# A change to a kernel

A Trainium2 kernel in raw Bass. Each change is traced through the code before it is run; then its result is given, and at the end why.

## The inputs

From the reference program:

~~~python
kernel_name = 'mk_gnn_resnorm_d1_gnn_r16_6e1e0a'
~~~

The reference program's inputs, by name, type and shape:

~~~text
x: float32 [3125, 128]
src: int32 [103125]
dst: int32 [103125]
L0_gnn_Wq1: float32 [128, 512]
L0_gnn_bq1: float32 [512]
L0_gnn_Wk1: float32 [128, 512]
L0_gnn_bk1: float32 [512]
L0_gnn_Wv1: float32 [128, 512]
L0_gnn_bv1: float32 [512]
L0_gnn_Ws1: float32 [128, 512]
L0_gnn_bs1: float32 [512]
L0_gnn_Wq2: float32 [512, 256]
L0_gnn_bq2: float32 [256]
L0_gnn_Wk2: float32 [512, 256]
L0_gnn_bk2: float32 [256]
L0_gnn_Wv2: float32 [512, 256]
L0_gnn_bv2: float32 [256]
L0_gnn_Ws2: float32 [512, 128]
L0_gnn_bs2: float32 [128]
~~~

## The kernel

This version passes the check below. Parts that the changes do not touch are left out, as marked.

~~~python
import math
from contextlib import ExitStack
import concourse.bass as bass
import concourse.mybir as mybir
F32 = mybir.dt.float32
F16 = mybir.dt.float16
BF16 = mybir.dt.bfloat16
I32 = mybir.dt.int32
ALU = mybir.AluOpType
ACT = mybir.ActivationFunctionType
AX = mybir.AxisListType
N = 3125
# ... lines 13 to 39 left out
WD = 6
CB = 150
CA = -(-N // CB)
ROWS = WD * CA
# ... lines 44 to 48 left out
WG = 5
NWP = WG * C
SLOTS = KW * C
# ... lines 52 to 60 left out
LOG_SPLIT = ((0, 112), (112, ROWS))
# ... lines 62 to 66 left out
SCALE = float(C) ** -0.5
# ... lines 68 to 76 left out
def wait(eng, sem, value):
    if not (isinstance(value, int) and value <= 0):
        eng.wait_ge(sem, value)
# ... lines 80 to 90 left out
        ident = sb("ident", [C, C])
        s_seen = ctx.enter_context(nc.semaphore("wait_seen"))
        h_max = sb("h_max", [C, H1, NT, 1])
        with ExitStack() as lay:
            def sb1(name, shape, dt=F32):
                return lay.enter_context(nc.sbuf_tensor(name, shape, dt))
            K_room = sb1("KT1", [C, H1 * 2 * N], F16)
            layer1 = {
                "featT": sb1("xT", [C, 1, N]),
                "K_room": K_room,
                "KT": K_room[:, :].rearrange("c (h a n) -> c h a n", h=H1, a=2),
                "V": sb1("V1", [C, NT, H1, 2, C], F16),
                "v_back": sb1("v_back1", [C, H1 * C]),
                "Wq": sb1("Wq1_sb", [C, 1, H1 * C]),
                "Ws": sb1("Ws1_sb", [C, 1, H1 * C]),
                "bq": sb1("bq1_sb", [C, H1]),
                "bs": sb1("bs1_sb", [TP, H1 * C]),
            }
            done = mask_and_projections(nc, x, src, dst, Wk1, bk1, Wv1, bv1, Wq1, bq1, Ws1, bs1,
                                        ident, layer1, mask_dram)
            attention(nc, 1, H1, 1, layer1, mask_dram, ident, s_seen, done, hT_dram=hT_dram, h_max=h_max)
        with ExitStack() as lay:
            def sb2(name, shape, dt=F32):
                return lay.enter_context(nc.sbuf_tensor(name, shape, dt))
            layer2 = {
                "featT": sb2("hT", [C, H1, N]),
                "KT": sb2("KT2", [C, H2, 2, N], F16),
                "V": sb2("V2", [C, NT, H2, 2, C], F16),
                "v_back": sb2("v_back2", [C, H2 * C]),
                "Wq": sb2("Wq2_sb", [C, H1, H2 * C]),
                "Ws": sb2("Ws2_sb", [C, H1, C]),
                "bq": sb2("bq2_sb", [C, H2]),
            }
            xres = sb2("xres", [TP, NT, C])
            stats = sb2("stats", [TP, NT, 6])
            projections2(nc, x, bs2, xres, Wk2, bk2, Wv2, bv2, Wq2, bq2, Ws2, layer2, hT_dram, h_max, ident)
            attention(nc, 2, H2, H1, layer2, mask_dram, ident, s_seen, xres=xres, y=xres, stats=stats, out=out)
class Scales:
    def __init__(self, nc, sb, sem, layer, H, KC, W, v_row, bias_cols, v_back, abs_w, up, bank, ident):
        self.nc, self.H, self.KC, self.W = nc, H, KC, W
        self.v_row, self.cols = v_row, bias_cols
        self.v_back, self.abs_w, self.bank, self.ident = v_back, abs_w, bank, ident
        self.top = sb(f"feature_max{layer}", [C, KC])
        self.top_b = sb(f"feature_max_b{layer}", [C, KC, C])
        self.abs_rows = sb(f"bias_rows{layer}", [C, 3, H * C])
        self.up = up
        names = ("abs_weights", "feature_bounds", "bounds_summed", "ratio", "root", "scales", "scale_columns", "scaled")
        (self.s_abs, self.s_top, self.s_bound, self.s_ratio, self.s_root, self.s_up, self.s_colp, self.s_scaled) = (
            sem(f"{n}_ready{layer}") for n in names)
    def magnitudes(self, act):
        for i in range(3):
            act.activation(self.abs_w[:, i, :, :], self.W[i][:, :, :], ACT.Abs).then_inc(self.s_abs, 1)
            act.activation(self.abs_rows[:, i, :], self.v_row[:, :] if i == 2 else self.abs_rows[:, i, :], ACT.Abs).then_inc(self.s_abs, 1)
    def root(self, act):
        act.wait_ge(self.s_ratio, 1)
        act.activation(self.up[:, 0, :], self.up[:, 0, :], ACT.Sqrt).then_inc(self.s_root, 1)
    def bounds(self, pe):
        pe.wait_ge(self.s_abs, 6)
        pe.wait_ge(self.s_top, 1)
        for i in range(3):
            for k in range(self.KC):
                last = pe.matmul(self.bank[i][:, 0:self.H * C], self.top_b[:, k, :], self.abs_w[:, i, k, :],
                                 start=k == 0, stop=k == self.KC - 1)
            last.then_inc(self.s_bound, 1)
    def columns(self, pe):
        pe.wait_ge(self.s_up, 1)
        for i in range(2):
            for h in range(self.H):
                n = i * self.H + h
                last = pe.matmul(self.bank[4][:, n:n + 1], self.up[0:1, i, h * C:(h + 1) * C], self.ident[0:1, 0:1],
                                 start=True, stop=True)
        last.then_inc(self.s_colp, 1)
    def largest(self, dve, link, features):
        link(dve.tensor_reduce(self.top[:, :], features, AX.XY, ALU.max, apply_absolute_value=True))
        dve.tensor_copy(self.top_b[:, :, :], self.top[:, :].unsqueeze(2).broadcast_to([C, self.KC, C])
                        ).then_inc(self.s_top, 1)
    def power(self, dve, link, to, of):
        link(dve.tensor_scalar(to.bitcast(I32), of.bitcast(I32), EXPONENT, None, ALU.bitwise_and))
    def inverse(self, dve, link, to, of, sem=None):
        link(dve.tensor_scalar(to.bitcast(I32), of.bitcast(I32), -1, INVERSE, ALU.mult, ALU.add), sem)
# ... lines 171 to 176 stand in the diff
        for i in range(3):
            dve.wait_ge(self.s_bound, i + 1)
            ins = dve.scalar_tensor_tensor(bound[:, i, :], self.bank[i][:, 0:H * C], TINY, bound[:, i, :], ALU.max, ALU.add)
        link(ins)
        self.power(dve, link, up[:, 0, :], bound[:, 0, :])
        self.inverse(dve, link, up[:, 0, :], up[:, 0, :])
        dve.tensor_tensor(up[:, 0, :], bound[:, 1, :], up[:, 0, :], ALU.mult).then_inc(self.s_ratio, 1)
        self.power(dve, link, self.v_back[:, :], bound[:, 2, :])
        self.inverse(dve, link, up[:, 2, :], self.v_back[:, :])
        dve.tensor_scalar(self.v_back[:, :], self.v_back[:, :], 1.0 / (V_UP * P_UP), None, ALU.mult)
        link(dve.tensor_scalar(up[:, 2, :], up[:, 2, :], V_UP, None, ALU.mult))
    def scale_weights(self, dve, link):
        up, H = self.up, self.H
# ... lines 190 to 200 stand in the diff
        for i in range(2):
            b = self.cols[i]
            dve.tensor_tensor(b[:, :], b[:, :], self.bank[4][:, i * H:(i + 1) * H], ALU.mult).then_inc(self.s_scaled, 1)
        self.wait_scaled(dve)
    def wait_weights(self, eng):
        eng.wait_ge(self.s_scaled, 2)
    def wait_rows(self, eng):
        eng.wait_ge(self.s_scaled, 4)
    def wait_scaled(self, eng):
        eng.wait_ge(self.s_scaled, 6)
def mask_and_projections(nc, x, src, dst, Wk, bk, Wv, bv, Wq, bq, Ws, bs,
                         ident, L, mask_dram):
    xT, KT, V = L["featT"], L["KT"], L["V"]
    with ExitStack() as ctx:
        def sb(name, shape, dt=F32):
            return ctx.enter_context(nc.sbuf_tensor(name, shape, dt))
        def sem(name):
            return ctx.enter_context(nc.semaphore(name))
        Wk_sb, Wv_sb = sb("Wk1_sb", [C, 1, H1 * C]), sb("Wv1_sb", [C, 1, H1 * C])
        bk_sb, bv_sb = sb("bk1_sb", [C, H1]), sb("bv1_sb", [C, H1 * C])
        abs_w = sb("abs_w1", [C, 3, 1, H1 * C])
        k_room = L["K_room"][:, :].bitcast(F32)
        xres = k_room[0:TP, 0:NT * C].rearrange("p (t c) -> p t c", c=C)
        up_at = (H1 - 1) * N
        up = k_room[:, up_at:up_at + 3 * H1 * C].rearrange("c (i n) -> c i n", i=3)
        minus = sb("minus_ident", [C, C], F16)
        hot = sb("hot", [C, HOTS, PAIR * WB * KW * (ROWS + CB)], BF16)
        rel = sb("rel", [C, 2, NWP * KW, 2], F16)
        row_iota, col_iota = sb("row_iota", [C, ROWS], F16), sb("col_iota", [C, CB], F16)
        log = sb("log", [ROWS, LOGS, WB * CB])
        zeros = sb("zeros", [1, 512], BF16)
        pick = sb("pick", [96, C], BF16)
        bias_parts = sb("bias_parts", [96, H1 * C], BF16)
        bias_at = up_at + 3 * H1 * C
        bias_left = k_room[0:96, bias_at:bias_at + H1 * C]
        bias_high = [k_room[0:96, bias_at + (2 + i) * 256:bias_at + (3 + i) * 256].bitcast(BF16) for i in range(2, 4)]
        tiny = sb("tiny", [ROWS, 1])
        last_i, last = sb("last_i", [CP, CG], I32), sb("last", [CP, CG])
        first_dst = sb("first_dst", [CP, NWP], F16)
        ones, ones_f = sb("ones", [CP, 1], BF16), sb("ones_f", [C, 1])
        window_dst = sb("window_dst", [C, WG])
        chunk_f, skip = sb("chunk_f", [C, WG]), sb("skip_in_chunk", [C, WG])
        chunk_i, start_i = sb("chunk_i", [C, WG], I32), sb("start_i", [C, WG], I32)
        inside, many = sb("inside", [C, 1]), sb("many", [1, 1], I32)
        def late(t0, n, dt):
            return V[:, t0:t0 + n, :, :, :].rearrange("p t h a c -> p (t h a c)").bitcast(dt)
        below = V[0:CP, 0:7, :, :, :].rearrange("p t h a c -> p (t h a c)").bitcast(BF16)[:, 0:CG * NWP
                                                                   ].rearrange("p (g w) -> p g w", g=CG)
        got = [late(10, 3, I32)[:, 0:WG * SLOTS], late(13, 3, I32)[:, 0:WG * SLOTS]]
        digit = late(16, 3, F32)[:, 0:WG * SLOTS]
        row_v, col_v = late(19, 3, F32)[:, 0:WG * SLOTS], late(22, 3, F32)[:, 0:WG * SLOTS]
        probe = late(7, 2, I32)[:, 0:WG * CE]
        lower = late(0, 2, F32)[:, 0:WG * CE]
        valid = late(3, 3, F32)[:, 0:WG * SLOTS]
        ends_i = hot[0:CP, 1, 0:4 * CG * CE].bitcast(I32).rearrange("p (a n) -> p a n", a=2)
        ends_f = ends_i.bitcast(F32)
        high = hot[0:CP, 2, 0:2 * CG * CE].bitcast(F32)
        listed = rel[:, :, :, :].rearrange("e a n b -> e (a n b)").bitcast(F32)
        row_of, col_of = listed[0:CE, 0:NCH], listed[0:CE, NCH:2 * NCH]
        batch_iota = abs_w[0:CE, 0, 0, 0:WB * ROWS // 2].bitcast(F16)
        base = abs_w[0:CE, 1, 0, 0:NBAT]
        hot_flat = hot[0:CE, :, :].rearrange("e r n -> e (r n)")
        SH = WB * ROWS + CB
        slow_rows = [hot_flat[:, i * SH:i * SH + WB * ROWS] for i in range(2 * SLOW)]
        slow_cols = [hot_flat[:, i * SH + WB * ROWS:(i + 1) * SH] for i in range(2 * SLOW)]
        banks = ctx.enter_context(nc.psum_tensor("mask_banks", [C, 8, 512], F32))
        bank = [banks[:, i, :] for i in range(8)]
        s_last = sem("chunk_ends_loaded")
        s_x, s_wk, s_bias, s_late = (sem(n) for n in ("x_loaded", "weights_loaded", "bias_loaded", "late_loaded"))
        s_ident0, s_ident, s_minus, s_const = (sem(n) for n in ("ident_zeroed", "ident_ready", "minus_ready", "const_ready"))
        s_dve = sem("dve_chain")
        s_xtp, s_xt = sem("xT_in_psum"), sem("xT_ready")
        s_below, s_chunkp, s_chunk = sem("chunks_below_ready"), sem("chunks_counted"), sem("first_chunk_ready")
        s_probe = [sem(f"probe{n}_loaded") for n in range(WG)]
        s_start = sem("start_ready")
        s_got = [[sem(f"window_{end}{n}_loaded") for n in range(WG)] for end in ("dst", "src")]
        s_list, s_lp = sem("edge_values_ready"), sem("edge_values_in_psum")
        s_rel = [sem("row_values_ready"), sem("column_values_ready")]
        s_in, s_inp, s_many = sem("inside_ready"), sem("inside_in_psum"), sem("many_ready")
        s_hot, s_cnt, s_log = sem("hot_ready"), sem("count_in_psum"), sem("logarithm_ready")
        s_stored = [sem(f"mask_stored{i}") for i in range(LOGS)]
        s_pad = sem("value_pad_cleared")
        s_part, s_parts = sem("bias_part_chain"), sem("bias_parts_ready")
        s_up, s_hi = sem("unit_in_psum"), sem("unit_hi_ready")
# ... lines 285 to 289 left out
        scales = Scales(nc, sb, sem, 1, H1, 1, (Wk_sb, L["Wq"], Wv_sb), bv_sb,
                        (bk_sb, L["bq"]), L["v_back"], abs_w, up, [bank[5], bank[6], bank[7], None, bank[6]], ident)
# ... lines 292 to 297 left out
        HALF = PAIR * WB * KW * ROWS
# ... lines 299 to 308 left out
        def row_hot(b, n):
            at = (b % PAIR * WB * KW + n) * ROWS
# ... lines 311 to 314 left out
        def counts(u):
            return banks[0:ROWS, BANKS_PER * u:BANKS_PER * (u + 1), 0:PER_BANK * CB]
# ... lines 317 to 334 left out
        with nc.Block() as block:
            @block.sync
            def _(sp):
# ... lines 338 to 347 left out
                for i, b in enumerate((bk, bq)):
                    sp.dma_start(scales.abs_rows[:, i, :], b.partition_broadcast(C)).then_inc(s_rows, 16)
# ... lines 350 to 365 left out
            def _(act):
# ... lines 367 to 374 left out
                def unit(m, part):
                    psum, *to = unit_parts(m)
                    act.wait_ge((s_up, s_lowp)[part], m + 1)
# ... lines 378 to 380 left out
                    if kind == "K":
                        h = t // NP
                        if h == H1 - 1:
                            act.wait_ge(s_parts, 6)
# ... lines 385 to 395 left out
                scales.magnitudes(act)
                act.wait_ge(s_const, 5)
                for b in range(NBAT):
                    if b in LISTS_AT:
                        column_values(LISTS_AT.index(b) + 1)
                    if b == ROOT_AT:
                        scales.root(act)
                    if b == KV_FROM:
                        scales.wait_scaled(act)
                    logarithm(b)
                    if b in unit_of:
                        unit(unit_of[b], 0)
                    if low_of(b) is not None:
                        unit(low_of(b), 1)
                act.wait_ge(s_late, 32)
                act.wait_ge(s_many, 1)
                is_many = act.value_load(many[0:1, 0:1], min_val=0, max_val=1)
                with act.If(is_many > 0):
                    for i in range(LOGS):
                        act.wait_ge(s_stored[i], LOG_STORED * len(range(i, NBAT, LOGS)))
                    for which, ends in enumerate((dst, src)):
                        act.dma_start(ends_i[:, which, :], ends.rearrange("(p n) -> p n", p=CP)).then_inc(s_ends, 16)
                    stores = mask_dram.rearrange("(n w j) (a b) -> n (j a) w b", w=WB, j=WD, b=CB)
                    def general_store(b, u):
                        act.wait_ge(s_gcnt, b + 1)
                        act.activation(log[:, u, :].rearrange("p (a b) -> p a b", a=BANKS_PER), counts(u), ACT.Ln,
                                       bias=tiny[:, 0:1], scale=math.e).then_inc(s_glog, 1)
                        act.wait_ge(s_glog, b + (PAIRS + 1))
                        for r0, r1 in LOG_SPLIT:
                            act.dma_start(stores[bass.ds(b, 1), r0:r1, :, :].rearrange("n p w b -> (n p) w b"),
                                          log[r0:r1, u, :].rearrange("p (w b) -> p w b", b=CB)).then_inc(s_gstored, 16)
                        act.wait_ge(s_gstored, b * LOG_STORED + LOG_STORED)
                    general_store(0, 0)
                    with act.Fori(0, NBAT // PAIRS) as i:
                        for u in range(PAIRS):
                            general_store(PAIRS * i + (u + 1), (u + 1) % PAIRS)
            @block.gpsimd
            def _(pool):
                pool.iota(first_dst[:, :], [[WD, NWP]], base=-int(MID), channel_multiplier=0,
                          allow_small_or_imprecise_dtypes=True).then_inc(s_const, 1)
                pool.memset(ones[:, :], 1.0).then_inc(s_const, 1)
                pool.iota(window_dst[:, :], [[WD * C, WG]], base=0, channel_multiplier=WD,
                          allow_small_or_imprecise_dtypes=True).then_inc(s_const, 1)
                pool.memset(ident[:, :], 0.0).then_inc(s_ident0, 1)
                pool.wait_ge(s_ident0, 1)
                pool.affine_select(out=ident[:, :], in_=ident[:, :], compare_op=ALU.not_equal, fill=1.0, base=0,
                                   pattern=[[-1, C]], channel_multiplier=1).then_inc(s_ident, 1)
                pool.memset(ones_f[:, :], 1.0).then_inc(s_const, 1)
                pool.memset(tiny[:, :], NO_COUNT).then_inc(s_const, 1)
                pool.iota(row_iota[:, :], [[1, ROWS]], base=0, channel_multiplier=0,
                          allow_small_or_imprecise_dtypes=True).then_inc(s_const, 1)
                pool.iota(col_iota[:, :], [[1, CB]], base=0, channel_multiplier=0,
                          allow_small_or_imprecise_dtypes=True).then_inc(s_const, 1)
                pool.wait_ge(s_chunk, 1)
                def load_probe(n):
                    pool.indirect_dma_start(probe[:, n * CE:(n + 1) * CE], None, dst.rearrange("(c e) -> c e", e=CE),
                                            bass.IndirectOffsetOnAxis(ap=chunk_i[:, n:n + 1], axis=0)).then_inc(s_probe[n], 16)
                def load_slots(n):
                    for which, ends in enumerate((dst, src)):
                        pool.indirect_dma_start(got[which][:, n * SLOTS:(n + 1) * SLOTS], None,
                                                ends.rearrange("(e one) -> e one", one=1),
                                                bass.IndirectOffsetOnAxis(ap=start_i[:, n:n + 1], axis=0)
                                                ).then_inc(s_got[which][n], 16)
                load_probe(0)
                pool.wait_ge(s_chunk, 2)
                load_probe(1)
                pool.wait_ge(s_start, 1)
                load_slots(0)
                for n in range(2, WG):
                    load_probe(n)
                pool.wait_ge(s_start, 2)
                for n in range(1, WG):
                    load_slots(n)
                pool.wait_ge(s_ident, 1)
                pool.tensor_scalar(minus[:, :], ident[:, :], -1.0, None, ALU.mult).then_inc(s_minus, 1)
                pool.wait_ge(scales.s_bound, 3)
                pool.iota(batch_iota, [[1, WB * ROWS]], base=0, channel_multiplier=0,
                          allow_small_or_imprecise_dtypes=True).then_inc(s_const, 1)
                pool.iota(base, [[-WB * ROWS, NBAT]], base=0, channel_multiplier=0,
                          allow_small_or_imprecise_dtypes=True).then_inc(s_const, 1)
                pool.memset(pick[:, :], 0.0).then_inc(s_part, 1)
# ... lines 477 to 482 stand in the diff
                pool.tensor_copy(bias_high[0], bias).then_inc(s_part, 1)
                pool.wait_ge(s_part, 2)
                pool.tensor_copy(bias_parts[0:32, :], bias_high[0][0:32, :]).then_inc(s_parts, 1)
                pool.tensor_tensor(bias_left, bias, bias_high[0], ALU.subtract).then_inc(s_part, 1)
                pool.wait_ge(s_part, 3)
                pool.tensor_copy(bias_high[1], bias_left).then_inc(s_part, 1)
# ... lines 489 to 494 stand in the diff
                def link(ins, sem=None):
                    chain[0] += sem is None
                    ins.then_inc(sem or s_dve, 1)
                    dve.wait_ge(sem or s_dve, chain[0] if sem is None else 1)
                dve.memset(zeros[:, :], 0.0).then_inc(s_log, PAIRS)
                dve.memset(many[:, :], 0).then_inc(s_glog, PAIRS)
                dve.wait_ge(s_last, 16)
                link(dve.tensor_scalar(last[:, :], last_i[:, :], -MID, None, ALU.add))
                dve.wait_ge(s_const, 3)
                def chunks_below(w0, w1, g0, g1):
                    for g in range(g0, g1):
                        dve.tensor_scalar(below[:, g, w0 * C:w1 * C], first_dst[:, w0 * C:w1 * C], last[:, g:g + 1], None,
                                          ALU.is_gt).then_inc(s_below, 1)
                def first_chunks(w0, w1):
                    dve.wait_ge(s_chunkp, w1)
                    link(dve.tensor_scalar(chunk_f[:, w0:w1], chunks_psum(w0)[:, w0:w1], float(NCH - 1), None, ALU.min))
                    dve.tensor_copy(chunk_i[:, w0:w1], chunk_f[:, w0:w1]).then_inc(s_chunk, 1)
                chunks_below(0, 1, 0, CG)
                chunks_below(1, WG, 0, SOON)
                first_chunks(0, 1)
                chunks_below(1, WG, SOON, CG)
                first_chunks(1, WG)
                def first_slots(g0, g1):
                    for n in range(g0, g1):
                        dve.wait_ge(s_probe[n], 16)
                    G = g1 - g0
                    e0, e1 = g0 * CE, g1 * CE
                    link(dve.tensor_tensor(lower[:, e0:e1].rearrange("p (n e) -> p n e", n=G),
                                           probe[:, e0:e1].rearrange("p (n e) -> p n e", n=G),
                                           window_dst[:, g0:g1].unsqueeze(2).broadcast_to([C, G, CE]), ALU.is_lt))
                    link(dve.tensor_reduce(skip[:, g0:g1], lower[:, e0:e1].rearrange("p (n e) -> p n e", n=G), AX.X, ALU.add))
                    link(dve.scalar_tensor_tensor(skip[:, g0:g1], chunk_f[:, g0:g1], float(CE), skip[:, g0:g1], ALU.mult, ALU.add))
                    dve.tensor_scalar(start_i[:, g0:g1], skip[:, g0:g1], float(E - SLOTS), None, ALU.min).then_inc(s_start, 1)
                def slot_values(g0, g1):
                    for n in range(g0, g1):
                        for which in range(2):
                            dve.wait_ge(s_got[which][n], 16)
                    G = g1 - g0
                    a, b = g0 * SLOTS, g1 * SLOTS
                    link(dve.tensor_scalar(digit[:, a:b], got[1][:, a:b], 1.0 / CB, 0.5 / CB - 0.5, ALU.mult, ALU.add))
                    link(dve.tensor_scalar(digit[:, a:b], digit[:, a:b], BIG, BIG, ALU.add, ALU.subtract))
                    row3, dst3 = (v[:, a:b].rearrange("p (n e) -> p n e", n=G) for v in (row_v, got[0]))
                    link(dve.tensor_tensor(row3, dst3, window_dst[:, g0:g1].unsqueeze(2).broadcast_to([C, G, SLOTS]), ALU.subtract))
                    dve.scalar_tensor_tensor(row_v[:, a:b], row_v[:, a:b], float(CA), digit[:, a:b], ALU.mult, ALU.add).then_inc(s_list, 1)
                    dve.scalar_tensor_tensor(col_v[:, a:b], digit[:, a:b], -float(CB), got[1][:, a:b], ALU.mult, ALU.add).then_inc(s_list, 1)
                def row_values(n):
                    dve.wait_ge(s_lp, n + 1)
                    dve.tensor_scalar(window_values(0, n), psum_values(0), -FAR, FAR, ALU.max, ALU.min).then_inc(s_rel[0], 1)
                def hots(d):
                    windows = range(d * PAIR * WB, min((d + 1) * PAIR, NBAT) * WB)
                    for i in range(2):
                        dve.wait_ge(s_rel[i], windows[-1] // C + 1)
                    wait(dve, s_cnt, PAIR * (d - HOTS + 1))
                    n = len(windows) * KW
                    for kind, (iota, width) in enumerate(((row_iota, ROWS), (col_iota, CB))):
                        values = rel[:, kind, windows[0] * KW:windows[0] * KW + n, :]
                        dve.tensor_tensor(
                            hot[:, d % HOTS, kind * HALF:kind * HALF + n * width].rearrange("e (n m two) -> e n m two", n=n, two=2),
                            iota[:, :].rearrange("e (m two) -> e m two", two=2).unsqueeze(1).broadcast_to([C, n, width // 2, 2]),
                            values.unsqueeze(2).broadcast_to([C, n, width // 2, 2]), ALU.is_equal).then_inc(s_hot, 1)
                first_slots(0, 1)
                slot_values(0, 1)
                row_values(0)
                dve.wait_ge(s_const, 7)
                for b in range(NBAT):
                    if b % PAIR == 0:
                        hots(b // PAIR)
                    if b == 0:
                        first_slots(1, WG)
                    if b == LARGEST_AFTER:
                        dve.wait_ge(s_xt, len(x_groups))
                        scales.largest(dve, link, xT[:, :, :].rearrange("c k (t n) -> c k t n", n=TP))
                    if b == LISTS_AFTER:
                        slot_values(1, WG)
                    if b - 1 in LISTS_AT:
                        row_values(LISTS_AT.index(b - 1) + 1)
                    if b == SCALE_AFTER:
                        dve.wait_ge(s_bias, 32)
                        scales.scale_bounds(dve, link)
                    if b == ROOT_AT + 1:
                        scales.scale_weights(dve, link)
# ... lines 576 to 583 stand in the diff
                        dve.tensor_scalar(many[:, :], bank[CHUNK_BANK][0:1, 511:512], float(E), None, ALU.is_lt).then_inc(s_many, 1)
                        dve.memset(V[:, NT - 1, :, :, :], 0.0).then_inc(s_pad, 1)
                def ends_on_partitions(which):
                    for n, (of, g0, g1) in enumerate(e_groups):
                        if of == which:
                            dve.wait_ge(s_ep, n + 1)
                            to = (row_of, col_of)[which].rearrange("e (p g) -> e g p", g=CG)[:, g0:g1, :]
                            dve.tensor_copy(to, bank[EB[n % 2]][0:CE, 0:(g1 - g0) * CP].rearrange("e (g p) -> e g p", p=CP)
                                            ).then_inc(s_e, 1)
                dve.wait_ge(s_many, 1)
                is_many = dve.value_load(many[0:1, 0:1], min_val=0, max_val=1)
                with dve.If(is_many > 0):
                    dve.wait_ge(s_ends, 32)
                    dve.wait_ge(s_cnt, NBAT)
                    dve.wait_ge(s_const, CONSTS)
                    link(dve.tensor_scalar(high, ends_i[:, 1, :], 1.0 / CB, 0.5 / CB - 0.5, ALU.mult, ALU.add))
                    link(dve.tensor_scalar(high, high, BIG, BIG, ALU.add, ALU.subtract))
                    dve.scalar_tensor_tensor(ends_f[:, 0, :], ends_i[:, 0, :], float(CA), high, ALU.mult, ALU.add
                                             ).then_inc(s_ends_list, 1)
                    dve.scalar_tensor_tensor(ends_f[:, 1, :], high, -float(CB), ends_i[:, 1, :], ALU.mult, ALU.add
                                             ).then_inc(s_ends_list, 1)
                    for which in range(2):
                        ends_on_partitions(which)
                    dve.wait_ge(s_e, len(e_groups))
                    def general_hots(b, c, u):
                        for i in range(SLOW):
                            chunk = c * SLOW + i
                            dve.tensor_scalar(slow_rows[u * SLOW + i], batch_iota, row_of[:, bass.ds(chunk, 1)],
                                              base[:, bass.ds(b, 1)], ALU.subtract, ALU.is_equal)
                            ins = dve.tensor_scalar(slow_cols[u * SLOW + i], col_iota[0:CE, :], col_of[:, bass.ds(chunk, 1)],
                                                    None, ALU.is_equal)
                        ins.then_inc(s_ghot, 1)
                    with dve.Fori(0, NBAT) as b:
                        general_hots(b, 0, 0)
                        with dve.Fori(0, NCH // SLOW // 2) as c:
                            for u in range(2):
                                dve.wait_ge(s_gfree, b * (NCH // SLOW) + (2 * c + u + 1))
                                general_hots(b, 2 * c + u + 1, 1 - u)
                        dve.wait_ge(s_gfree, b * (NCH // SLOW) + NCH // SLOW)
            @block.tensor
            def _(pe):
                pe.wait_ge(s_const, 3)
                for n in range(WG):
                    pe.wait_ge(s_below, CG if n == 0 else 2 * CG)
                    for g in range(CG):
                        last_mm = pe.matmul(chunks_psum(n)[:, n:n + 1], below[:, g, n * C:(n + 1) * C], ones[:, :],
                                            start=g == 0, stop=g == CG - 1)
                    last_mm.then_inc(s_chunkp, 1)
                def list_transposes(n):
                    pe.wait_ge(s_list, 2 if n == 0 else 4)
                    for i in range(2):
                        wait(pe, s_rel[i], n)
                    if n > 0:
                        pe.wait_ge(scales.s_ratio, 1)
                    for i, values in enumerate((row_v, col_v)):
                        for k in range(KW):
                            ins = pe.transpose(bank[LIST_BANKS[i]][:, k * C:(k + 1) * C],
                                               values[:, n * SLOTS + k * C:n * SLOTS + (k + 1) * C], ident[:, :])
                    ins.then_inc(s_lp, 1)
                def unit(m):
                    wait(pe, s_lo, m - UNIT_BANKS + 1)
                    psum = unit_bank(m)
                    kind, t = order[m]
                    if kind == "K":
                        h, (a, b) = t // NP, PIECES[t % NP]
                        ins = pe.matmul(psum[:, 0:b - a], Wk_sb[:, 0, h * C:(h + 1) * C], xT[:, 0, a:b], start=True, stop=True,
                                        skip_group_check=True)
                    else:
                        r = width_of(t)
                        pe.wait_ge(s_parts, 6)
                        pe.matmul(psum[0:r, :], xT[:, 0, t * C:t * C + r], Wv_sb[:, 0, :], start=True, stop=False,
                                  skip_group_check=True)
                        ins = pe.matmul(psum[0:r, :], pick[:, 0:r], bias_parts[:, :], start=False, stop=True,
                                        skip_group_check=True)
                    ins.then_inc(s_up, 1)
                def unit_low(m):
                    psum, hi, _ = unit_parts(m)
                    pe.wait_ge(s_hi, m + 1)
                    kind, t = order[m]
                    r = C if kind == "K" else width_of(t)
# ... lines 664 to 674 left out
                for b in range(NBAT):
# ... lines 676 to 685 left out
                    if b == BOUNDS_AT:
                        pe.wait_ge(s_xt, len(x_groups))
                        scales.bounds(pe)
                    if b == ROOT_AT + 2:
                        scales.columns(pe)
# ... lines 691 to 695 left out
                    if b == KV_FROM:
                        scales.wait_weights(pe)
# ... lines 698 to 706 left out
                with pe.If(is_many > 0):
# ... lines 708 to 717 left out
                    def general_batch(b, u):
                        pe.wait_ge(s_glog, b + 1)
                        for j in range(BANKS_PER):
                            pe.matmul(counts(u)[:, j, :], zeros[:, 0:ROWS], zeros[:, 0:PER_BANK * CB], start=True, stop=False, skip_group_check=True)
                        CS = NCH // SLOW
                        def chunks(c, half):
                            pe.wait_ge(s_ghot, b * CS + (c + 1))
                            for i in range(SLOW):
                                for j in range(WB):
                                    ins = pe.matmul(window_counts(u, j, ROWS), slow_rows[half * SLOW + i][:, j * ROWS:(j + 1) * ROWS],
# ... lines 728 to 733 left out
                        for j in range(BANKS_PER):
                            ins = pe.matmul(counts(u)[:, j, 0:1], zeros[:, 0:ROWS], zeros[:, 0:1], start=False, stop=True,
# ... lines 736 to 741 left out
    return range(s_last.num, scales.s_scaled.num + 1)
def projections2(nc, x, bs2, xres, Wk, bk, Wv, bv, Wq, bq, Ws, L, hT_dram, h_max, ident):
    hT, KT, V = L["featT"], L["KT"], L["V"]
    with ExitStack() as ctx:
# ... lines 746 to 751 left out
        up = sb("scale_up2", [C, 3, H2 * C])
# ... lines 753 to 763 left out
        scales = Scales(nc, sb, sem, 2, H2, H1, (Wk_sb, L["Wq"], Wv_sb), bv_sb,
                        (bk_sb, L["bq"]), L["v_back"], abs_w, up, bank, ident)
        with nc.Block() as block:
            @block.sync
            def _(sp):
# ... lines 769 to 771 left out
                for i, b in enumerate((bk, bq)):
                    sp.dma_start(scales.abs_rows[:, i, :], b.partition_broadcast(C)).then_inc(s_rows, 16)
# ... lines 774 to 780 left out
            def _(act):
# ... lines 782 to 787 left out
                scales.magnitudes(act)
                scales.root(act)
                scales.wait_scaled(act)
# ... lines 791 to 798 left out
            def _(pool):
# ... lines 800 to 804 left out
                pool.tensor_tensor(xres[:, :, :], xres[:, :, :],
                                   bs_sb[:, :].unsqueeze(1).broadcast_to([TP, NT, C]), ALU.add).then_inc(s_added, 1)
                pool.wait_ge(s_added, 1)
            @block.vector
            def _(dve):
                chain = [0]
                def link(ins, sem=None):
                    chain[0] += sem is None
                    ins.then_inc(sem or s_dve, 1)
                    dve.wait_ge(sem or s_dve, chain[0] if sem is None else 1)
                link(dve.memset(V[:, NT - 1, :, :, :], 0.0))
                scales.largest(dve, link, h_max[:, :, :, :])
                dve.wait_ge(s_bias, 32)
                scales.scale(dve, link)
# ... lines 819 to 824 left out
                for p, (a, b) in enumerate(JPIECES):
# ... lines 826 to 830 left out
                    for t in blocks_in((a, b)):
# ... lines 832 to 834 left out
                        dve.tensor_tensor(v_now[0:r, t % 2, :, :].rearrange("p h c -> p (h c)"),
                                          bank[2 + t % 2][0:r, 0:H2 * C], bv_sb[0:r, :], ALU.add).then_inc(s_v, 1)
# ... lines 837 to 840 left out
            def _(pe):
                scales.bounds(pe)
                scales.columns(pe)
                scales.wait_weights(pe)
# ... lines 845 to 861 left out
def attention(nc, layer, H, KC, L, mask_dram, ident, s_seen, done=(), hT_dram=None, h_max=None, xres=None, y=None, stats=None, out=None):
    featT, KT, V, v_back, Wq, Ws, bq = (L[n] for n in ("featT", "KT", "V", "v_back", "Wq", "Ws", "bq"))
    W = H * C if layer == 1 else C
    with ExitStack() as ctx:
# ... lines 866 to 945 left out
        with nc.Block() as block:
# ... lines 947 to 1007 left out
            def _(pool):
# ... lines 1009 to 1022 left out
                def finish(t, h):
# ... lines 1024 to 1026 left out
                    pool.tensor_tensor(o, o, v_back[0:TP, h * C:(h + 1) * C], ALU.mult).then_inc(s_back, 1)
                    pool.wait_ge(s_w2, s + 1)
                    pool.wait_ge(s_back, s + 1).then_inc(s_seen, 1)
                    pool.tensor_scalar(o, o, weight[:, h % 2:h % 2 + 1], None, ALU.mult).then_inc(s_wtd, 1)
                    pool.wait_ge(s_skip, t + 1)
                    pool.wait_ge(s_wtd, s + 1)
                    if layer == 1:
                        if h == 0:
                            wait(pool, s_rp, t)
                        pool.tensor_tensor(rows[:, h * C:(h + 1) * C], o, skip[:, h * C:(h + 1) * C],
                                           ALU.add).then_inc(s_out, 1)
                    elif h == 0:
                        pool.tensor_tensor(rows[:, :], o, skip[:, :], ALU.add).then_inc(s_out, 1)
                    else:
                        pool.wait_ge(s_out, s)
                        pool.tensor_tensor(y[:, bass.ds(t, 1), :].rearrange("p a c -> p (a c)"), o, rows[:, :],
                                           ALU.add).then_inc(s_out, 1)
# ... lines 1044 to 1130 left out
            def _(dve):
                def clear_mask(t, p):
# ... lines 1133 to 1139 left out
                    dve.scalar_tensor_tensor(piece, piece, STEEP, piece, ALU.mult, ALU.min).then_inc(s_cleared, 1)
                def masked_scores(s, h, p, parity):
# ... lines 1142 to 1149 left out
                    dve.tensor_tensor_reduce(out=prob[:, h % 2, a:b], in0=score_bank(h, p)[0:TP, 0:b - a], in1=mask[:, parity, a:b],
                                             scale=1.0, scalar=-3.0e38, op0=ALU.add, op1=ALU.max,
                                             accum_out=piece_max[:, h % 2, p:p + 1]).then_inc(s_masked, 1)
                    if p == NP - 1:
# ... lines 1154 to 1157 left out
                        dve.tensor_scalar(neg_max[:, h % 2:h % 2 + 1], neg_top[:, :], LOG_P_UP, None, ALU.add).then_inc(s_max, 1)
# ... lines 1159 to 1163 left out
                def weights(s, h, k):
                    if k == 1:
                        dve.wait_ge(s_exp, EP * (s + 1))
                        dve.tensor_reduce(all_total[:, :], total[:, h % 2, :], AX.X, ALU.add).then_inc(s_steps, 1)
                    if k == 2:
                        dve.wait_ge(s_steps, 3 * s + 1)
                        dve.tensor_scalar(denom[:, :], all_total[:, :], (1.0 if layer == 1 else float(H2)) / P_UP,
                                          EPS_DENOM, ALU.mult, ALU.add).then_inc(s_steps, 1)
# ... lines 1172 to 1174 left out
                    if k == 4:
                        dve.wait_ge(s_steps, 3 * s + 3)
                        wait(dve, s_wtd, s - 1)
                        dve.tensor_scalar(weight[:, h % 2:h % 2 + 1], neg_max[:, h % 2:h % 2 + 1], NO_EDGE, inv[:, 0:1],
                                          ALU.is_lt, ALU.mult).then_inc(s_w2, 1)
                def value_sum(s, h):
# ... lines 1181 to 1184 left out
                    dve.tensor_tensor(summed[:, h % 2, :], O[0:TP, 0:C], summed[:, h % 2, :], ALU.add).then_inc(s_sum, 1)
# ... lines 1186 to 1200 left out
                def normed_rows(t):
                    g = next(n for n, (a, b) in enumerate(NORM_GROUPS) if a <= t < b)
                    dve.wait_ge(s_inv, g + 1)
                    dve.tensor_scalar(y[:, t, :], y[:, t, :], moments[:, t, 0:1], dev[:, t:t + 1],
                                      ALU.subtract, ALU.mult).then_inc(s_normed, 1)
                def tile(t, i, parity):
                    for h in range(H):
                        s = t * H + h
                        for k in range(NP):
# ... lines 1210 to 1232 left out
                            if k == 0 and h == 1:
                                dve.wait_ge(s_sp, t + 1)
                                wait(dve, s_out, t * H)
                                add = L["bs"][:, :] if layer == 1 else xres[:, bass.ds(t, 1), :].rearrange("p a c -> p (a c)")
                                dve.tensor_tensor(skip[:, :], B_skip[0:TP, 0:W], add, ALU.add).then_inc(s_skip, 1)
# ... lines 1238 to 1375 left out
~~~

## The check

Each version is built for the chip and then run in the instruction-level simulator with its race detector on. The run must end, and the outputs must be finite and agree with the reference within bounds. A version can fail by a data race, a semaphore race, a deadlock, NaN or inf, wrong values, a read of memory that it has not written, or a refusal by the build. The simulator fills memory that was never written with NaN and refuses most reads of bytes that still belong to an earlier tile.

## Change 1, to the kernel above

~~~diff
--- before.py
+++ after.py
@@ -171,6 +171,7 @@
     def scale(self, dve, link):
         self.scale_bounds(dve, link)
         self.scale_weights(dve, link)
+        self.multiply_weights(dve)
         self.scale_columns(dve, link)
     def scale_bounds(self, dve, link):
         up, bound, H = self.up, self.abs_rows, self.H
@@ -190,11 +191,14 @@
         dve.wait_ge(self.s_root, 1)
         self.power(dve, link, up[:, 0, :], up[:, 0, :])
         self.inverse(dve, link, up[:, 1, :], up[:, 0, :], self.s_up)
+    def multiply_weights(self, eng):
+        up, H = self.up, self.H
+        eng.wait_ge(self.s_up, 1)
         for i in (0, 2, 1):
             w = self.W[i]
             factor = up[:, i, :].unsqueeze(1).broadcast_to([C, self.KC, H * C])
-            dve.tensor_tensor(w[:, :, :], w[:, :, :], factor, ALU.mult).then_inc(self.s_scaled, 1)
-        dve.tensor_tensor(self.v_row[:, :], self.v_row[:, :], up[:, 2, :], ALU.mult).then_inc(self.s_scaled, 1)
+            eng.tensor_tensor(w[:, :, :], w[:, :, :], factor, ALU.mult).then_inc(self.s_scaled, 1)
+        eng.tensor_tensor(self.v_row[:, :], self.v_row[:, :], up[:, 2, :], ALU.mult).then_inc(self.s_scaled, 1)
     def scale_columns(self, dve, link):
         H = self.H
         dve.wait_ge(self.s_colp, 1)
@@ -477,6 +481,7 @@
                 pool.wait_ge(s_part, 1)
                 for i in range(3):
                     pool.memset(pick[32 * i:32 * i + 1, :], 1.0).then_inc(s_parts, 1)
+                scales.multiply_weights(pool)
                 scales.wait_rows(pool)
                 pool.wait_ge(s_parts, 3)
                 bias = bv_sb[0:96, :]
@@ -489,6 +494,10 @@
                 pool.wait_ge(s_part, 4)
                 pool.tensor_copy(bias_parts[32:64, :], bias_high[1][32:64, :]).then_inc(s_parts, 1)
                 pool.tensor_tensor(bias_parts[64:96, :], bias_left[64:96, :], bias_high[1][64:96, :], ALU.subtract).then_inc(s_parts, 1)
+                pool.wait_ge(s_list, 4)
+                pool.tensor_scalar(valid, row_v, -0.5 * (ROWS - 1), 0.0, ALU.add, ALU.abs_max).then_inc(s_part, 1)
+                pool.wait_ge(s_part, 5)
+                pool.tensor_scalar(valid, valid, 0.5 * ROWS, None, ALU.is_lt).then_inc(s_part, 1)
             @block.vector
             def _(dve):
                 chain = [0]
@@ -576,8 +585,7 @@
                     if b == ROOT_AT + 5:
                         scales.scale_columns(dve, link)
                     if b == CHECK_AFTER:
-                        link(dve.tensor_scalar(valid, row_v, float(ROWS), None, ALU.is_lt))
-                        link(dve.scalar_tensor_tensor(valid, row_v, 0.0, valid, ALU.is_ge, ALU.mult))
+                        dve.wait_ge(s_part, 6)
                         dve.tensor_reduce(inside[:, :], valid, AX.X, ALU.add).then_inc(s_in, 1)
                     if b == CHECK_AFTER + 4:
                         dve.wait_ge(s_inp, 1)
~~~

### Trace

1. The diff, hunk by hunk.
 - `scale` (the all-in-one form, called by layer 2) gains `self.multiply_weights(dve)` between `scale_weights` and `scale_columns`.
 - `scale_weights` ends at `inverse(..., self.s_up)`. The three weight products and the `v_row` product move to `multiply_weights(self, eng)`, which first waits `s_up >= 1`. Buffers: `W[0..2]`, `v_row`, `up`. Semaphores: `s_up`, `s_scaled`.
 - The layer 1 pool stream gains `scales.multiply_weights(pool)` before `scales.wait_rows(pool)`.
 - The pool tail gains a wait `s_list >= 4` and two `tensor_scalar` on `valid`/`row_v`, with `s_part` going to 5 and 6.
 - DVE at `CHECK_AFTER` drops its two linked operations on `valid` and waits `s_part >= 6`.

2. Layer 2 first. DVE runs `scale_bounds`, then `scale_weights`, whose last `link` already waits `s_up >= 1`. The new wait passes at once. The four products run on DVE in the order 0, 2, 1, `v_row`, so `s_scaled` reaches 4. `scale_columns` then adds two on the same queue. All six increments come from one engine in one order, as before, so layer 2 keeps its meaning.

3. Layer 1, inputs of the moved products. Does pool see finished `up`? `up[:, 2, :]` is written under `link(...)` in `scale_bounds`, `up[:, 0, :]` by a linked `power`, and `up[:, 1, :]` by the instruction that increments `s_up`. The pool wait on `s_up` therefore covers all three rows. `Scales.magnitudes` reads `W` and `v_row` on ACT; `bounds` waits `s_abs >= 6`, increments `s_bound`, and DVE consumes that before `s_up`. The pool writes are ordered after those ACT reads.

4. Are the products legal on pool? Every operand is SBUF fp32: `W[i]`, `up` (a view of `K_room`) and `bv_sb`. No PSUM operand occurs, which is the restriction the Trainium skill's PSUM page puts on GpSimd. `scale_columns`, which reads `bank[4]`, stays on DVE.

5. Pool progress: does it reach `multiply_weights` without needing DVE work beyond it? It waits `s_bound >= 3`, then `s_part >= 1` (its own), then `s_up`. DVE produces `s_up` at `b == ROOT_AT + 1` after `s_root` from ACT. None of these printed waits needs a pool product, so no cycle appears here.

6. The `s_scaled` counts in layer 1, by hand. Pool adds 1 (Wk), 2 (Wv), 3 (Wq), 4 (`v_row`). DVE adds one for `bk_sb` and one for `L["bq"]` at `b == ROOT_AT + 5`. The waiters are PE `wait_weights` at 2, pool `wait_rows` at 4, and `wait_scaled` at 6 on ACT and DVE. Before the change DVE's own queue put the two column increments fifth and sixth. What orders them after pool's four now?

7. DVE's path to the columns is `self.inverse(..., self.s_up)`, some batches, then `dve.wait_ge(self.s_colp, 1)`. `s_colp` comes from PE's `columns`, which waits `s_up >= 1` only. Pool's products also start from `s_up >= 1`. Both branches fork from the same increment, and `columns` waits for none of pool's products. The intermediate `hots` wait on `s_rel` and `s_cnt`, and the printed lines tie neither to pool's products.

8. A possible schedule follows. `s_up` fires; pool is still in its `iota` or `memset` work or in the Wk product; PE transposes the scale rows; DVE runs both column products, so `s_scaled` is 2 from DVE alone. Alternatively pool has finished Wk and Wv when DVE adds its two: the value is 4, and pool's `wait_rows` passes while Wq and `v_row` are unfinished. The GPSIMD page of the Trainium skill says program order does not hold one core behind another's share, so pool's own queue is not a substitute for a wait where another core's share is read.

9. Could another edge rescue the order? The new `dve.wait_ge(s_part, 6)` follows pool's whole sequence, `wait_rows` included. It would order the columns only if `CHECK_AFTER` lay at or before a batch preceding the `ROOT_AT + 5` step. The constants are in left-out lines. The `if` for `ROOT_AT + 5` stands before the one for `CHECK_AFTER`, so even with equal batches the columns come first. The printed sequence of steps (largest, lists, bounds, root, columns, check) reads as chronological, which points to a later check.

10. The thresholds at 6 remain sound, since 6 is the full total. ACT's writes into the K region of `up`, after `wait_scaled` at `KV_FROM` and, for head `H1 - 1`, `s_parts >= 6`, come after all products. The collision is limited to pool's wait at 4.

11. The validity test. CA = ceil(3125/150) = 21, so ROWS = 126. The new form is |row − 62.5| < 63. Row 0 gives 62.5 and passes; row 125 gives 62.5 and passes; rows −1 and 126 give 63.5 and fail. The rows are integers after the `BIG` rounding, so the result equals the old pair of comparisons.

12. Counts on `s_part`: `pick` memset 1, first high part 2, left 3, second high part 4, the new operations 5 and 6. Pool is the only incrementer, and the wait at 5 separates the two writes of `valid`. `row_v` is finished at `s_list >= 4`. `valid` aliases `below`; the slot lists derive from `chunk_i`, which follows the last `s_chunkp`, so PE's reads of `below` are past. DVE's reduce follows `s_part >= 6`. This part closes.

13. Weighing. The offload of `valid` holds. The moved products keep their data inputs but split `s_scaled` between pool and DVE, with a partial threshold, 4, that a mix of both engines' increments can meet. This is present independently of the timing that occurs, and a semaphore check would meet it at the ambiguous wait, before or alongside the data race on `v_row` that would follow. Wrong values need an unlucky schedule. The forecast is a semaphore race on the layer 1 `s_scaled`, with the unseen batch constants as the main doubt.

Verdict before the run: it fails with a semaphore race (chance of passing: 14 in 100).

### Result

The version was refused by the build.

~~~text
AssertionError: tensor_scalar on nc.gpsimd: op0=add and op1=abs_max must each be one of bypass, add, subtract, mult, max, min, is_equal, is_gt, is_ge, is_le, is_lt, the Pool engine's TENSOR_SCALAR op set (neuron-cc: NCC_IXCG966 "Instruction engine check failed (Pool)"; a bit-vector op pair is a Vector-engine-only form there, NCC_IBIR766). not_equal and the bit-vector ops run on nc.vector.tensor_scalar; divide, pow, mod and abs_max on neither engine's tensor_scalar
  line 1381, in kernel: build(nc, *args)
  line 109, in build: done = mask_and_projections(nc, x, src, dst, Wk1, bk1, Wv1, bv1, Wq1, bq1, Ws1, bs1,
  line 436, in mask_and_projections: @block.gpsimd
  line 498, in _: pool.tensor_scalar(valid, row_v, -0.5 * (ROWS - 1), 0.0, ALU.add, ALU.abs_max).then_inc(s_part, 1)
~~~

## Trying a fix

The message refuses `pool.tensor_scalar(valid, row_v, -0.5 * (ROWS - 1), 0.0, ALU.add, ALU.abs_max)`: `add` is in the Pool set it lists, `abs_max` is on neither engine's `tensor_scalar`. Change 1 wrote that line; step 11 tested its arithmetic only. A repair needs 0 <= row < 126 from listed operations. Clamping to 0..125, subtracting `row_v` and comparing with 0 does it for integers, keeps the test on Pool and raises the final `s_part` to 7. The refusal stopped the build before step 8's fault could show: DVE's two column increments of `s_scaled` follow `s_up`, not Pool's four, so they can help to satisfy the wait at 4 too early. `scale_columns` must first wait for 4, the one place that orders both increments.

~~~diff
--- before.py
+++ after.py
@@ -203,4 +203,5 @@
         H = self.H
         dve.wait_ge(self.s_colp, 1)
+        self.wait_rows(dve)
         for i in range(2):
             b = self.cols[i]
@@ -496,7 +497,9 @@
                 pool.tensor_tensor(bias_parts[64:96, :], bias_left[64:96, :], bias_high[1][64:96, :], ALU.subtract).then_inc(s_parts, 1)
                 pool.wait_ge(s_list, 4)
-                pool.tensor_scalar(valid, row_v, -0.5 * (ROWS - 1), 0.0, ALU.add, ALU.abs_max).then_inc(s_part, 1)
+                pool.tensor_scalar(valid, row_v, 0.0, float(ROWS - 1), ALU.max, ALU.min).then_inc(s_part, 1)
                 pool.wait_ge(s_part, 5)
-                pool.tensor_scalar(valid, valid, 0.5 * ROWS, None, ALU.is_lt).then_inc(s_part, 1)
+                pool.tensor_tensor(valid, valid, row_v, ALU.subtract).then_inc(s_part, 1)
+                pool.wait_ge(s_part, 6)
+                pool.tensor_scalar(valid, valid, 0.0, None, ALU.is_equal).then_inc(s_part, 1)
             @block.vector
             def _(dve):
@@ -586,5 +589,5 @@
                         scales.scale_columns(dve, link)
                     if b == CHECK_AFTER:
-                        dve.wait_ge(s_part, 6)
+                        dve.wait_ge(s_part, 7)
                         dve.tensor_reduce(inside[:, :], valid, AX.X, ALU.add).then_inc(s_in, 1)
                     if b == CHECK_AFTER + 4:
~~~

`max`, `min` and `is_equal` are in the printed set, and Pool already runs a `tensor_tensor` with `subtract`. Waits at 5, 6 and 7 separate the writes of `valid` and its reader. The wait for 4 puts the column increments after all four products; in layer 2 DVE makes those four itself. The risk is the left-out batch constants: a check before `ROOT_AT + 1` would deadlock, since Pool waits for `s_up` first. The order of the steps makes that unlikely. Chance of passing: 80 in 100.

The patched version failed with a data race.

~~~text
RaceCondition: Serialization hazard (Pool instruction with Q7 core 0 writing SBUF partitions 32-47 then Pool instruction with Q7 core 2 writing SBUF partitions 32-47): the earlier instruction is Pool instruction #35 and engine Pool is only synchronized with Pool instructions through #33 when the current instruction issues; two Q7 cores both reading, or both writing, the same 16 SBUF partitions at the same time can corrupt data and hang the Pool engine (seen on trn2 hardware). Make the Pool engine wait for the earlier instruction's completion before it issues the current one.
Earlier instruction:
I-1030 :  PL Memset out=[dt.bfloat16@pick_set+4096:[[128, 1], [1, 128]]] mode=Const constant=16256  update:S[bias_parts_ready]++1
Current instruction:
[cut]
~~~

### A second try, on top of the first

The build now accepts the operations, so the first fault is gone; the run exposes another that it hid. The message names a memset of `pick` at offset 4096, 32 rows of 128: the pass `i = 1`, Pool instruction #35. Core 0 writes partitions 32-47 there, as cores count from the operand's start. The current instruction is cut; likely it is the first product of `multiply_weights`, whose core 2 writes 32-47. Change 1 put the products ahead of `pool.wait_ge(s_parts, 3)`, the wait for those memsets. That wait must come first. The same slip stands at the tail: the copy into `bias_parts[32:64, :]` and the subtract into `bias_parts[64:96, :]` precede the full-height `valid` operations without a wait. `s_parts` at 6 covers both.

~~~diff
--- before.py
+++ after.py
@@ -483,7 +483,7 @@
                 for i in range(3):
                     pool.memset(pick[32 * i:32 * i + 1, :], 1.0).then_inc(s_parts, 1)
+                pool.wait_ge(s_parts, 3)
                 scales.multiply_weights(pool)
                 scales.wait_rows(pool)
-                pool.wait_ge(s_parts, 3)
                 bias = bv_sb[0:96, :]
                 pool.tensor_copy(bias_high[0], bias).then_inc(s_part, 1)
@@ -497,4 +497,5 @@
                 pool.tensor_tensor(bias_parts[64:96, :], bias_left[64:96, :], bias_high[1][64:96, :], ALU.subtract).then_inc(s_parts, 1)
                 pool.wait_ge(s_list, 4)
+                pool.wait_ge(s_parts, 6)
                 pool.tensor_scalar(valid, row_v, 0.0, float(ROWS - 1), ALU.max, ALU.min).then_inc(s_part, 1)
                 pool.wait_ge(s_part, 5)
~~~

Three memsets raise `s_parts` to 3 and three bias operations to 6, all issued by Pool before the respective wait, so neither wait can deadlock. Every product and every `valid` operation then starts after the offset-partition writes have completed. No count changes. The doubt left is the unseen batch constants, on which the place of the check and the later reuse of `V` by ACT depend. Chance of passing: 82 in 100.

The patched version passed the check.

The run confirms the accepted ops and both Pool waits together; it isolates no hunk, and the patched version was not run on a chip. The patch cures the fault for the check. DVE now gives up overlapping its columns with Pool's products. "the one place" is false: a wait in `columns` before `s_colp` would serve too. PE and ACT wait on `s_parts` too. The likely check position was guessed.

## Why change 1 failed

The op set for Pool's `tensor_scalar` comes from the message and applies while the stream is traced. Before the change the test ran on DVE with a comparison pair that the build accepted.

Before, the products ran on DVE, and Pool's wait preceded the bias copies.

On a chip. The build refuses this version, so no program exists and nothing reaches a chip.

The trace in hindsight. Step 11 checked the new test's arithmetic and assumed its op pair legal on Pool. Step 4 checked operands only, and only for the moved products; step 12 closed the offload on counts and aliasing, so its "This part closes" is false. Step 13's claim that the offload of `valid` holds is false, and the verdict named a semaphore race where the build refused the version. The clue was an op used nowhere else in the printed code.

Step 8 recalled that Pool's queue does not order its cores, but applied it only to `s_scaled`. Step 5 listed Pool's waits without asking what covers the offset memsets of `pick`, and step 12 did not ask it of the offset writes to `bias_parts`. The first try's run raised the hazard at `pick`; the slip at the tail was mended from the code, and no run tested it alone.

Steps 6 to 9 named a fault on `s_scaled` that no run tested. In the patched version `self.wait_rows(dve)` puts the column increments after Pool's four. The pass also shows that the check does not come before batch `ROOT_AT + 1`, since DVE would then wait for a Pool stream that waits for `s_up`. Whether it comes before `ROOT_AT + 5`, where its own wait would have ordered the columns, stays open.

To carry over. When elementwise work moves from DVE to Pool, check each `op0` and `op1` against the ops that Pool's `tensor_scalar` accepts before checking the algebra, above all an op used nowhere else in the code. Then check that a completion wait or an explicit drain separates it from each Pool instruction, before or after it, in which another core reads the same 16 partitions that it reads, or writes the same 16 that it writes, as operands that start at different partitions can bring about.
